# Gated cross-attention block followed by a top-2 mixture-of-experts feed-forward layer

A Trainium2 kernel in raw Bass, and a series of changes to it. Each change is traced through the code, then its result is given.

The kernel runs five engine programs that synchronise only through semaphores. Attention over 8 token tiles runs as 32 pipelined steps: the tensor engine projects, transposes and multiplies, while Scalar, Vector and GpSimd evacuate, normalise, apply the softmax and round. The feed-forward part runs as 24 units: units 0 to 5 and 22 to 23 apply the shared experts to the tiles of `xs`, and units 6 to 21 process 31 expert blocks of 128 rows, in pairs with one left for unit 21, read from `zbuf` through the table in `bbase`. Expert results are scattered to `ybuf`, reloaded into `yg`, weighted by `coef` and added into `xs` before the store. `link` makes the Vector engine wait on `dchain` for its own previous result, and counters such as `hid_done`, `out_done` and `y_out` order the engines and the DMAs.

## The inputs

The reference program's inputs, by name, type and shape:

~~~text
x: float32 [16, 64, 256]
ctx_2048: float32 [16, 64, 256]
g_xattn: float32 [1]
g_ffn: float32 [1]
L0_xattn_ln_w: float32 [256]
L0_xattn_ln_b: float32 [256]
L0_xattn_wq: float32 [2048, 256]
L0_xattn_wq_scale: float32 []
L0_xattn_q_in_scale: float32 [256]
L0_xattn_wqx: float32 [2048, 256]
L0_xattn_wqx_scale: float32 []
L0_xattn_qx_in_scale: float32 [256]
L0_xattn_wk: float32 [1024, 256]
L0_xattn_wk_scale: float32 []
L0_xattn_k_in_scale: float32 [256]
L0_xattn_wv: float32 [1024, 256]
L0_xattn_wv_scale: float32 []
L0_xattn_v_in_scale: float32 [256]
L0_xattn_w_kv_x: float32 [2048, 256]
L0_xattn_qln_w: float32 [128]
L0_xattn_qln_b: float32 [128]
L0_xattn_kln_w: float32 [128]
L0_xattn_kln_b: float32 [128]
L0_xattn_qxln_w: float32 [128]
L0_xattn_qxln_b: float32 [128]
L0_xattn_kxln_w: float32 [128]
L0_xattn_kxln_b: float32 [128]
L0_xattn_wproj: float32 [256, 4096]
L0_xattn_proj_w_scale: float32 []
L0_xattn_proj_in_scale: float32 []
L0_xattn_proj_smooth: float32 [4096]
L0_ffn_router_w: float32 [16, 256]
L0_ffn_router_bias: float32 [16]
L0_ffn_Wu: float32 [16, 256, 128]
L0_ffn_Wg: float32 [16, 256, 128]
L0_ffn_Wd: float32 [16, 128, 256]
L0_ffn_Su: float32 [1, 256, 256]
L0_ffn_Sg: float32 [1, 256, 256]
L0_ffn_Sd: float32 [1, 256, 256]
~~~

## The kernel

This version passes the check below. Parts that the changes do not touch are left out, as marked.

~~~python
from contextlib import ExitStack
import numpy as np
import concourse.bass as bass
from concourse import mybir
F32 = mybir.dt.float32
F16 = mybir.dt.float16
BF16 = mybir.dt.bfloat16
U16 = mybir.dt.uint16
U32 = mybir.dt.uint32
ALU = mybir.AluOpType
ACT = mybir.ActivationFunctionType
AX = mybir.AxisListType
P = 128
NB, S, H = 16, 64, 256
TOK = NB * S
NT = TOK // P
HC = H // P
D = 128
NH, G = 16, 8
NE, TOPK, FE = 16, 2, 128
NSH = 2
NX = NE + NSH
EPS = 1e-5
FP8_MAX = 448.0
SCORE_SCALE = 1.0 / float(np.sqrt(D))
WKV_SCALE = 64.0
NROWV = 2 * NE + 8 + 2
CAP = TOK
SLOTS = NE * CAP
NBLK = 31
NPAIR = (NBLK + 1) // 2
ROW = H + 1
WE = 3 * H
TOPG = [(0, 6), (6, 7), (7, 8)]
POSG = [(0, 6), (6, 8)]
HOME = 7
ROWG = [(0, 6), (6, 7), (7, 8)]
FIRST = 6
NUNIT = NT + NPAIR
COL = {}
# ... lines 41 to 47 left out
NCOL = _n
BANKS = [("k", 0), ("q", 0), ("q", 1), ("v", 0),
# ... lines 50 to 52 left out
XORDER = ("k", "q", "v", "qx")
FOLDS = [(kind, b, c) for group in (BANKS[0:4], BANKS[4:8], BANKS[8:12], BANKS[12:16])
         for kind, b in group for c in range(2)]
NFOLD = len(FOLDS) // 4
BY_POOL = [5, 7, 9, 11]
ON_PE = [0]
# ... lines 59 to 64 left out
def live(n, back):
    return not isinstance(n, int) or 0 <= n - back < 4 * NT
def shared_tile(u):
    return u if u < FIRST else u - NPAIR if u >= FIRST + NPAIR else None
def parts(s):
    return range(min(2, NBLK - 2 * s))
def parts_of(u):
    return range(2) if shared_tile(u) is not None else parts(u - FIRST)
def landed(s):
    return 16 * sum(len(parts(r)) for r in range(s % 3, s + 1, 3))
# ... lines 75 to 84 left out
def build(nc, x, cols, rowc, ident, cen, tri, slot, ctxT, wkvN, wqN, wkN, wvN, wqxN, wpT, rwT, wffn, out):
    ctx = ExitStack()
    with ctx:
        def sb(name, shape, dt):
            return ctx.enter_context(nc.sbuf_tensor(name, shape, dt))
        def bank(name):
            return ctx.enter_context(nc.psum_tensor(name, [P, 512], F32))
        def sem(name):
            return ctx.enter_context(nc.semaphore(name))
        NU = 4
        NHT = NT // 2
        XW = 4 * HC * P
# ... lines 97 to 112 left out
        NW = {"k": G * D, "q": NH * D, "v": G * D, "qx": NH * D}
# ... lines 114 to 155 left out
        NLH = 12
# ... lines 157 to 196 left out
        zT = xT
        wup = [qT[:, i, :, :].rearrange("p h t -> p (h t)").rearrange("p (b o) -> p b o", b=2) for i in range(2)]
        yg = wp[:, :, :].rearrange("p h o -> p (h o)").bitcast(F32).rearrange("p (t k d) -> p t k d", t=NT, k=TOPK)
        rws = sb("rws", [P, HC, NE], F32)
        trif = sb("trif", [P, P], F32)
        trih = sb("trih", [P, P], F16)
        oneh = sb("oneh", [P, P], F16)
        slots = sb("slots", [P, NT * TOPK], U32)
        fill = sb("fill", [P, ROW], F32)
        chosen = sb("chosen", [P, NT, NE], F16)
        m8 = sb("m8", [P, NT, 8], F32)
        i8 = sb("i8", [P, NT, 8], U32)
        i8f = sb("i8f", [P, NT, 8], F32)
        rmax = sb("rmax", [P, NT], F32)
        rsum = sb("rsum", [P, NT], F32)
        etop = sb("etop", [P, NT, TOPK], F32)
        rank = sb("rank", [P, NT, TOPK], F32)
        coef = sb("coef", [P, NT, TOPK], F32)
        pos = sb("pos", [P, NT, TOPK], U32)
        count = sb("count", [P, NE], F32)
        nblk = sb("nblk", [P, NE], F32)
        lastb = sb("lastb", [P, NE], F32)
        below = sb("below", [P, 2, NE], F32)
        upto = sb("upto", [P, NE, NE], F16)
        bnum = sb("bnum", [P, 4], F32)
        bbase = sb("bbase", [P, 2], U32)
        bslot = sb("bslot", [P, NBLK], U32)
        zbuf = nc.dram_tensor("zbuf", [SLOTS + P, ROW], F32).ap()
        ybuf = nc.dram_tensor("ybuf", [TOPK * TOK, H], F32).ap()
        def fold_bank(j):
            if j >= NFOLD or j in (4, 5):
                return pv_ps[j % 2]
            return (headT_ps, probT_ps)[j % 2]
        def next_folds(n, i):
            if not isinstance(n, int) or n >= 3:
                return range(0)
            return range(NFOLD * (n + 1) + 2 * i, NFOLD * (n + 1) + 2 * i + 2)
        def low_on(engine, j):
            return len([i for i in range(j + 1) if (i in BY_POOL) == (engine == "pool")])
        fold_full = [reg1[:, 0:512], reg1[:, 512:1024]]
        def late_folds(n):
            return range(4, NFOLD) if isinstance(n, int) and n == 0 else range(0)
# ... lines 239 to 246 left out
        def col(name, c=0):
            a = COL[name][0] + c
            return colv[:, a:a + 1]
# ... lines 250 to 327 left out
        rexp_done = sem("rexp_done")
        mask_done = sem("mask_done")
        rank_done = sem("rank_done")
        pos_done = sem("pos_done")
        scattered = sem("scattered")
        table_done = sem("table_done")
        zb_ld = [sem(f"zb_ld{i}") for i in range(3)]
        idx_done = sem("idx_done")
        zbT_done = sem("zbT_done")
        zbT_evac = sem("zbT_evac")
        up_done = sem("up_done")
        silu_done = sem("silu_done")
        hid_done = sem("hid_done")
        down_done = sem("down_done")
        we_done = sem("we_done")
        out_done = sem("out_done")
        y_out = [sem(f"y_out{i}") for i in range(3)]
        yg_ld = [sem(f"yg_ld{t}") for t in range(NT)]
        y_ready = sem("y_ready")
        stored = sem("stored")
        up_ps = [proj_ps[0], headT_ps]
        down_ps = [score_ps, pv_ps[0]]
        zbT_ps = [out_ps, pv_ps[1]]
        route_ps = proj_ps[1][:, 0:NT * NE].rearrange("p (t e) -> p t e", e=NE)
        count_ps = proj_ps[1][:, NT * NE:(NT + 1) * NE]
        ZBANKS = [(proj_ps[0], 0, 2), (proj_ps[1], 2, 4), (proj_ps[0], 4, 6), (proj_ps[0], 6, 7), (out_ps, 7, 8)]
        def row_of(t, k):
            return zrow[0][:, t, k, :] if t < HOME else zrow[1][:, t - HOME, k, :]
        def logits_of(t0, t1):
            return route_ps[:, t0:t1, :] if t1 < NT else out_ps[:, H:H + NE].unsqueeze(1)
        block = ctx.enter_context(nc.Block())
        @block.sync
        def _(sp):
            for half in range(2):
                sp.dma_start(xs[:, half * NHT * H:(half + 1) * NHT * H].rearrange("p (t d) -> p t d", t=NHT),
                             x[half * NHT * P:(half + 1) * NHT * P, :].rearrange("(t p) d -> p t d", p=P))\
                  .then_inc(ld_x[half], 16)
            sp.wait_ge(ld_w["k"], 16)
            sp.dma_start(ctx_st.rearrange("p (c t) -> p c t", c=HC),
                         ctxT.rearrange("(c p) t -> p c t", p=P)).then_inc(ld_ctx, 16)
            sp.wait_ge(ld_w["q"], 16)
            sp.dma_start(wkv_st, wkvN).then_inc(ld_wkv, 16)
            sp.wait_ge(ld_wp, 16)
            sp.wait_ge(fill_ready, 1)
            sp.dma_start(zbuf.rearrange("(r p) w -> p r w", p=P),
                         fill[:, :].unsqueeze(1).to_broadcast([P, SLOTS // P + 1, ROW])).then_inc(fill_done, 16)
            sp.wait_ge(proj_done, 4 * NU * NT)
            for i in range(5):
                part = slice(0, NSH * WE) if i == 0 else slice((4 * i - 2) * WE, (4 * i + 2) * WE)
                sp.dma_start(wall[:, part], wffn[:, part]).then_inc(ld_we[i], 16)
            sp.wait_ge(table_done, 1)
            base = [sp.value_load(bbase[j:j + 1, 0:1], min_val=0, max_val=SLOTS) for j in range(2)]
            sp.wait_ge(fill_done, 16)
            sp.wait_ge(scattered, 16 * NT * TOPK)
            for s in range(NPAIR):
                if s >= 3:
                    sp.wait_ge(zbT_done, s - 2)
                    sp.wait_ge(idx_done, s - 2)
                for b in (range(1) if s == 0 else parts(s)):
                    sp.dma_start(zb[s % 3][:, b, :], zbuf[bass.ds(base[b], P), :]).then_inc(zb_ld[s % 3], 16)
                base = [sp.value_load(bbase[j:j + 1, 0:1], min_val=0, max_val=SLOTS)
                        for j in range(2 * s + 2, min(2 * s + 4, NBLK))]
            for i in range(3):
                sp.wait_ge(y_out[i], landed(max(range(i, NPAIR, 3))))
            yrows = ybuf.rearrange("(k t p) d -> t p k d", k=TOPK, t=NT)
            for t in range(NT):
                sp.dma_start(yg[:, t, :, :], yrows[t]).then_inc(yg_ld[t], 16)
            for t in range(NT):
                sp.wait_ge(y_ready, t + 1)
                sp.dma_start(out[t * P:(t + 1) * P, :], xs[:, t * H:(t + 1) * H]).then_inc(stored, 16)
            sp.wait_ge(stored, 16 * NT)
        @block.gpsimd
        def _(gp):
# ... lines 401 to 405 left out
            def inputs_over_scale(T):
                gp.wait_ge(xT_evac, 4)
                ge(gp, xgrid_done, T)
                gp.tensor_tensor(xin[:, :].rearrange("p (j c t) -> p j c t", j=4, c=HC),
                                 xT[:, :, bass.ds(T * P, P)].unsqueeze(1).to_broadcast([P, 4, HC, P]),
                                 sinv[:, :].rearrange("p (j c) -> p j c", j=4).unsqueeze(3)
                                 .to_broadcast([P, 4, HC, P]), ALU.mult).then_inc(xin_done, 1)
            for i, j in enumerate(BY_POOL):
                _, _, (high, low) = fold_source(j)
# ... lines 415 to 419 left out
            def context_halves():
# ... lines 421 to 424 left out
                gp.tensor_tensor(ctxl[:, :, :].rearrange("p c t -> p (c t)"), ctx_st, high, ALU.subtract)\
                  .then_inc(ctx_ready, 1)
            def chained(sem, ins, count):
                ins.then_inc(sem, 1)
                gp.wait_ge(sem, count)
            xin16 = xin[:, :].bitcast(F16)
            def inputs_big(T):
                gp.wait_ge(xmag_done, T + 1)
                gp.tensor_tensor(xin16, xin[:, :], xm[:, :], ALU.add).then_inc(xbig_done, 1)
            def inputs_grid(T):
                gp.wait_ge(xbig_done, T + 1)
                gp.tensor_tensor(xq[:, bass.ds(T * XW, XW)], xin16, xm[:, :], ALU.subtract).then_inc(xgrid_done, 1)
            def variance(n, x):
                gp.wait_ge(bn_done, n + 1)
                ge(gp, coef_done, n)
                gp.tensor_tensor(va[:, :], st[:, :, 2], epsc[:, x, :], ALU.add).then_inc(var_done, 1)
                gp.wait_ge(var_done, n + 1)
                gp.tensor_tensor(vw[:, :], va[:, :], newt[:, 0, :], ALU.mult).then_inc(achain, 1)
# ... lines 443 to 500 left out
            def round_values(w, u):
                gp.wait_ge(mag_done, w + 1)
                gp.tensor_tensor(ys[:, :], yv[:, :], ym[:, :], ALU.add).then_inc(big_done, 1)
                gp.wait_ge(big_done, w + 1)
                gp.wait_ge(op_done, w - 1)
                gp.tensor_tensor(catq[u % 2], ys[:, :], ym[:, :], ALU.subtract).then_inc(catq_done, 1)
            round_values(last - 3, 1)
            twin_rows(6, 7)
            normalise(last - 1, 1)
            scatter(0)
            scatter(1)
            for s in range(NPAIR):
                gp.wait_ge(out_done, FIRST + s + 1)
                gp.wait_ge(idx_done, s + 1)
                for b in parts(s):
                    gp.indirect_dma_start(ybuf, bass.IndirectOffsetOnAxis(bslot[:, 2 * s + b:2 * s + b + 1], 0),
                                          yb[s % 3][:, b, :], None, bounds_check=TOPK * TOK - 1,
                                          oob_is_err=False).then_inc(y_out[s % 3], 16)
        @block.scalar
        def _(act):
            act.dma_start(colv[:, :], cols).then_inc(ld_cols, 16)
            act.dma_start(idf[:, :], ident).then_inc(ld_small, 16)
            act.dma_start(cenf[:, :], cen).then_inc(ld_small, 16)
            act.dma_start(rowv[:, :], rowc).then_inc(ld_route, 16)
            act.dma_start(trif[:, :], tri).then_inc(ld_route, 16)
            act.dma_start(slots[:, :], slot).then_inc(ld_route, 16)
            act.dma_start(rws[:, :, :], rwT.rearrange("(c p) e -> p c e", p=P)).then_inc(ld_route, 16)
            act.wait_ge(ld_cols, 16)
            a = COL["g_x"][0]
            act.activation(th[:, :], colv[:, a:a + 2], ACT.Tanh).then_inc(tanh_done, 1)
            act.preload_act_table_set("natural_log_exp_and_others")
            def root(n, src, mid, dst):
                act.wait_ge(ln_in, n + 1)
                act.activation(mid, src, ACT.Ln).then_inc(ln_mid, 1)
                act.wait_ge(ln_mid, n + 1)
                act.activation(dst, mid, ACT.Exp, scale=-0.5).then_inc(ln_root, 1)
            act.wait_ge(ld_small, 32)
            act.activation(cenb[:, :], cenf[:, :], ACT.Copy)
            act.activation(idb0[:, :], idf[:, :], ACT.Copy).then_inc(cen_done, 1)
            act.wait_ge(prep_done, 1)
            root(0, tw[:, 0, :], tw[:, 1, :], tw[:, 2, :])
            def fold_high(j):
# ... lines 543 to 547 left out
                if j in BY_POOL:
                    i = BY_POOL.index(j)
                    ge(act, fold_pool, i - 1)
                    dst = fold_full[i % 2]
                act.activation(dst, src, ACT.Copy, scale=scale).then_inc(fold_hi, 1)
            for j in range(2):
                fold_high(j)
            act.wait_ge(xT0_done, 1)
            for c in range(HC):
                act.activation(xT[:, c, 0:P], proj_ps[1][:, c * P:(c + 1) * P], ACT.Identity,
                               scale=col("lnw", c), bias=col("lnb", c)).then_inc(xT0_evac, 1)
            def inputs_out(half):
                o = P if half == 0 else 0
                for c in range(HC):
                    act.wait_ge(xT_done, HC * half + c + 1)
                    act.activation(xT[:, c, half * 512 + o:half * 512 + 512], wide_ps[c][:, o:512], ACT.Identity,
                                   scale=col("lnw", c), bias=col("lnb", c)).then_inc(xT_evac, 1)
            inputs_out(0)
            for j in range(2, 4):
                fold_high(j)
            def evacuate(n, c, i):
                act.wait_ge(proj_done, 4 * n + i + 1)
                ge(act, headT_done, 3 * (n - 2) + i + 1)
                act.activation(raw[c % 2][i], proj_ps[i % 2][:, :], ACT.Copy).then_inc(proj_evac, 1)
            def values_out(t, c):
                n = NU * t + c
                act.wait_ge(proj_done, 4 * n + 4)
                ge(act, pv_done, n - 3)
                scale = col("s_v") if c < 2 else 1.0 / WKV_SCALE
                act.activation(vv[:, c, :], proj_ps[1][:, :], ACT.Copy, scale=scale).then_inc(v_full, 1)
            def roots(n):
                act.wait_ge(var_done, n + 1)
                act.activation(vl[:, :], va[:, :], ACT.Ln).then_inc(log_done, 1)
                act.wait_ge(log_done, n + 1)
                act.activation(r0[:, :], vl[:, :], ACT.Exp, scale=-0.5).then_inc(root_done, 1)
            def norm_bank0(n, c):
                act.wait_ge(coef_done, n + 1)
                for h in range(4):
                    r = raw[c % 2][0][:, h * D:(h + 1) * D]
                    ins = act.activation(r, r, ACT.Copy, scale=cw[:, h:h + 1])
                ins.then_inc(norm0_done, 1)
            def heads_out(n, c, i):
                kind, b = BANKS[4 * c + i]
# ... lines 591 to 599 left out
                act.activation(dst, ps[:, :].rearrange("p (h t) -> p h t", h=4), ACT.Identity,
                               scale=col(kind + "w"), bias=col(kind + "b")).then_inc(headT_evac, 1)
            def expo(w, s):
                act.wait_ge(sub_done, w + 1)
                act.activation(prob[s], prob[s], ACT.Exp, scale=SCORE_SCALE).then_inc(exp_done, 1)
            def prob_copy(w, s):
                act.wait_ge(probT_done, w + 1)
                ge(act, pv_done, w - 1)
                act.activation(probT[s], probT_ps[:, :], ACT.Copy).then_inc(prob_out, 1)
            def step(t, c):
                n, before = NU * t + c, (c - 1) % NU
# ... lines 611 to 653 left out
            def z_out(i):
                ps, t0, t1 = ZBANKS[i]
                act.wait_ge(z_done, i + 1)
                act.activation(zT[:, :, t0 * P:t1 * P].rearrange("p c (t o) -> p c t o", o=P),
                               ps[:, 0:(t1 - t0) * HC * P].rearrange("p (t c o) -> p c t o", c=HC, o=P),
                               ACT.Copy).then_inc(z_evac, 1)
            def router_exp():
                act.wait_ge(rexp_in, 1)
                act.activation(expd[:, :, :], expd[:, :, :], ACT.Exp).then_inc(rexp_done, 1)
# ... lines 663 to 669 left out
            def late_twins():
                act.wait_ge(rows_done, NT)
                act.activation(zrow[1][:, :, 1, 0:H], zrow[1][:, :, 0, 0:H], ACT.Copy).then_inc(twin_done, 1)
            def unit_silu(u):
                act.wait_ge(up_done, u + 1)
                ge(act, hid_done, u - 1)
                w = len(parts_of(u))
                act.activation(sil[u % 2].rearrange("p (b f) -> p b f", b=2)[:, 0:w, :],
                               up_ps[u % 2][:, :].rearrange("p (b m f) -> p b m f", b=2, m=2)[:, 0:w, 0, :],
                               ACT.Silu).then_inc(silu_done, 1)
            def block_rows(s):
                act.wait_ge(zbT_done, s + 1)
                ge(act, up_done, FIRST + s - 1)
                w = len(parts(s)) * HC * P
                act.activation(zTb[s % 2].rearrange("p b c t -> p (b c t)")[:, 0:w], zbT_ps[s % 2][:, 0:w],
                               ACT.Copy).then_inc(zbT_evac, 1)
            def block_weights(s):
                base = [NSH * WE + act.value_load(bbase[j:j + 1, 1:2], min_val=0, max_val=(NE - 1) * WE)
                        for j in range(2 * s, min(2 * s + 2, NBLK))]
                ge(act, up_done, FIRST + s - 1)
                for b in parts(s):
                    ins = act.activation(wup[s % 2][:, b, :], wall[:, bass.ds(base[b], 2 * H)], ACT.Copy)
                ins.then_inc(we_done, 1)
            last = NU * NT
            run_steps(act, step, {last - 3: lambda: row_root(0),
# ... lines 695 to 700 left out
            row_root(1)
            heads_out(last - 1, 3, 0)
            expo(last - 2, 0)
            heads_out(last - 1, 3, 1)
            heads_out(last - 1, 3, 2)
            rows_out(6)
            z_out(3)
            prob_copy(last - 2, 0)
            expo(last - 1, 1)
            act.preload_act_table_set("silu_and_others")
            unit_silu(0)
            prob_copy(last - 1, 1)
            unit_silu(1)
            act.preload_act_table_set("natural_log_exp_and_others")
            row_root(2)
            act.preload_act_table_set("silu_and_others")
            z_out(4)
            late_twins()
            for u in range(2, FIRST):
                unit_silu(u)
            act.wait_ge(table_done, 1)
            second = act.value_load(bbase[1:2, 0:1], min_val=0, max_val=SLOTS)
            act.wait_ge(fill_done, 16)
            act.wait_ge(scattered, 16 * NT * TOPK)
            act.dma_start(zb[0][:, 1, :], zbuf[bass.ds(second, P), :]).then_inc(zb_ld[0], 16)
            for i in range(1, 5):
                act.wait_ge(ld_we[i], 16)
            for i in range(2):
                block_weights(i)
                block_rows(i)
            for u in range(FIRST, NUNIT):
                unit_silu(u)
                if u - FIRST + 2 < NPAIR:
                    block_weights(u - FIRST + 2)
                    block_rows(u - FIRST + 2)
            act.preload_act_table_set("natural_log_exp_and_others")
            router_exp()
        @block.tensor
        def _(pe):
            def fold(j):
                kind, b, c = FOLDS[j]
                if kind == "vx":
                    return
                before = None if j < 2 or j in (4, 5) else j - 4 if 6 <= j < 10 else j - 2
                if before in BY_POOL:
                    pe.wait_ge(fold_hi, before + 1)
                elif before is not None:
                    ge(pe, fold_lo, low_on("dve", before))
                pe.wait_ge(ld_wkv if kind == "kx" else ld_w[kind], 16)
                m = cenf if kind == "kx" else idb0 if kind == "v" else cenb
                for h in range(4):
                    mm = pe.matmul(fold_bank(j)[:, h * D:(h + 1) * D],
                                   wraw[kind][:, 4 * b + h, c * P:c * P + P], m[:, :], start=True, stop=True)
                mm.then_inc(fold_done, 1)
            pe.wait_ge(ld_small, 32)
# ... lines 756 to 773 left out
            def project(t, c, i):
                kind, b = BANKS[4 * c + i]
                n = NU * t + c
                if i == 1:
                    ge(pe, v_full, n)
                else:
                    ge(pe, proj_evac, 3 * n + (0, 0, 1, 2)[i])
                ps = proj_ps[i % 2][:, :]
                first = isinstance(t, int) and t == 0
                if first:
                    j = FOLDS.index((kind, b, 1))
                    pe.wait_ge(fold_lo, low_on("dve", j))
                    ge(pe, fold_pool, low_on("pool", j))
                k = 0
                if kind in ("kx", "vx"):
                    if first:
                        pe.wait_ge(ctx_ready, 1)
                    o = (G * D if kind == "vx" else 0) + 512 * b
                    for a, w in ((ctxh, wkvh), (ctxh, wkvl), (ctxl, wkvh)):
                        for ch in range(HC):
                            lhs = a[:, ch, bass.ds(t * P, P)]
                            mm = pe.matmul(ps, lhs, w[:, ch, o:o + 512], start=(k == 0), stop=(k == 5))
                            k += 1
                else:
                    j = XORDER.index(kind)
                    pe.wait_ge(xgrid_done, t + 1)
                    for ch in range(HC):
                        lhs = xq[:, bass.ds(t * XW + (j * HC + ch) * P, P)]
                        for w in (whi, wlo):
                            mm = pe.matmul(ps, lhs, w[kind][:, ch, 512 * b:512 * b + 512],
                                           start=(k == 0), stop=(k == 3))
                            k += 1
                mm.then_inc(proj_done, 1)
            def head_transposes(n, c, i):
                pe.wait_ge((norm0_done, norm1_done, norm2_done)[i], n + 1)
                if i == 1:
                    ge(pe, sub_done, n)
                else:
                    ge(pe, headT_evac, 3 * n + (0, 0, 1)[i])
                ps = (headT_ps, score_ps, headT_ps)[i]
                for h in range(4):
                    if i > 0:
                        dst = ps[:, :].rearrange("p (g b h s) -> p g b h s", g=2, b=2, h=2)\
                            [:, h // 2, :, h % 2, :]
                    else:
                        dst = ps[:, h * P:(h + 1) * P]
                    mm = pe.transpose(dst, raw[c % 2][i][:, h * D:(h + 1) * D], idf[:, :])
                mm.then_inc(headT_done, 1)
# ... lines 822 to 835 left out
            def values(w, u):
                pe.wait_ge(prob_out, w + 1)
                pe.wait_ge(v_full, w + 1)
                if isinstance(w, int) and w == 0:
                    pe.wait_ge(fold_lo, low_on("dve", 4 * NFOLD - 1))
                ge(pe, y_done, w)
                pT = probT[u % 2]
                for g in range(4):
                    for b in range(2):
                        rows = slice(b * S, (b + 1) * S)
                        mm = pe.matmul(pv_ps[b][:, g * P:(g + 1) * P], vv[rows, u, g * D:(g + 1) * D],
                                       pT[rows, g * P:(g + 1) * P], start=True, stop=True)
                mm.then_inc(pv_done, 1)
            def output(w, u, tile):
                pe.wait_ge(catq_done, w + 1)
                if u == 0:
                    ge(pe, res_done, tile)
                for h in range(8):
                    mm = pe.matmul(out_ps[:, 0:H], catq[u % 2][:, h * P:(h + 1) * P], wp[:, 8 * u + h, :],
                                   start=(u == 0 and h == 0), stop=(u == NU - 1 and h == 7))
                mm.then_inc(op_done, 1)
# ... lines 857 to 898 left out
            def step(t, c):
                n, before = NU * t + c, (c - 1) % NU
                proj, heads, attend = live(n, 0), live(n, 1), live(n, 2)
                if proj:
                    project(t, c, 0)
                if isinstance(n, int) and n == 0:
                    input_transposes(1)
                for j in late_folds(n):
                    fold(j)
                for j in next_folds(n, 0):
                    fold(j)
                if live(n, 3):
                    prob_transposes(n - 3, (c - 3) % 2)
                if attend:
                    scores(n - 2, c % 2)
                if proj:
                    project(t, c, 1)
                for j in next_folds(n, 1):
                    fold(j)
                if live(n, 3):
                    values(n - 3, (c - 3) % NU)
                if live(n, 4) and proj:
                    output(n - 4, c, t - 1)
                if proj:
                    project(t, c, 2)
                for j in next_folds(n, 2):
                    fold(j)
                if heads:
                    head_transposes(n - 1, before, 0)
                if live(n, 4) and not proj:
                    output(n - 4, c, t - 1)
                if proj:
                    project(t, c, 3)
                for j in next_folds(n, 3):
                    fold(j)
                if heads:
                    head_transposes(n - 1, before, 1)
                if heads:
                    head_transposes(n - 1, before, 2)
                if isinstance(n, int) and n == 0:
                    pe.wait_ge(xT_evac, 2 * HC)
                if isinstance(n, int) and n == NU - 1:
                    pe.wait_ge(ld_wp, 16)
            for j in range(2, 4):
                fold(j)
            def unit_up(u, z, w):
                ge(pe, hid_done, u - 1)
                for b in parts_of(u):
# ... lines 947 to 1056 left out
        def _(ve):
            links = [0]
            def link(ins):
                links[0] += 1
                ins.then_inc(dchain, 1)
                ve.wait_ge(dchain, links[0])
            def newton(r, v, a, b):
# ... lines 1064 to 1155 left out
            def stats(n, c, i):
# ... lines 1157 to 1160 left out
                if i == 2:
                    ins.then_inc(bn_done, 1)
            def softmax_in(w, s):
                s3 = score_ps[:, :].rearrange("p (g t) -> p g t", t=S)
# ... lines 1165 to 1171 left out
            def softmax_sum(w, s):
                ve.wait_ge(exp_done, w + 1)
                ve.tensor_reduce(sm[:, :], prob[s].rearrange("p (g t) -> p g t", t=S), AX.X,
                                 ALU.add).then_inc(sum_done, 1)
                ve.wait_ge(sum_done, w + 1)
                ve.reciprocal(rinv[:, s, :], sm[:, :]).then_inc(rinv_done, 1)
            def over_smooth(w, u, y=yv):
                ve.wait_ge(pv_done, w + 1)
                y3 = y[:, :].rearrange("p (h t) -> p h t", t=P)
                for b in range(2):
                    ins = ve.tensor_tensor(y3[:, :, b * S:(b + 1) * S],
                                           pv_ps[b][:, :].rearrange("p (h t) -> p h t", t=S),
                                           smi[:, 8 * u:8 * u + 8].unsqueeze(2).to_broadcast([P, 8, S]),
                                           ALU.mult)
                ins.then_inc(y_done, 1)
            def quantise(w, u, y=yv, by_pool=False):
                ve.wait_ge(y_done, w + 1)
# ... lines 1189 to 1192 left out
            def residual(t):
# ... lines 1194 to 1197 left out
                ve.wait_ge(res_done, t + 1)
                ve.bn_stats(tst[:, bass.ds(t, 1), :].rearrange("p a b -> p (a b)"), xt).then_inc(rstat_done, 1)
            def step(t, c):
                n, before = NU * t + c, (c - 1) % NU
# ... lines 1202 to 1233 left out
            def route_constants():
                ve.wait_ge(ld_route, 64)
                ve.tensor_copy(trih[:, :], trif[:, :])
                ve.tensor_scalar(fill[:, H:ROW].bitcast(U32), slots[:, 0:1], float(TOPK * TOK), None,
                                 ALU.add).then_inc(fill_ready, 1)
                link(ve.tensor_tensor(upto[:, :, :], iota.unsqueeze(1).to_broadcast([P, NE, NE]),
                                      iota.unsqueeze(2).to_broadcast([P, NE, NE]), ALU.is_le))
            def rows_in(g):
# ... lines 1242 to 1245 left out
                link(ins)
                ve.tensor_scalar(tw[:, 0, t0:t1], var[:, t0:t1], EPS, None, ALU.add).then_inc(ln_in, 1)
            def rows_scale(g):
                r = slice(*ROWG[g])
# ... lines 1250 to 1258 left out
            def late_rows():
                ve.wait_ge(scale_done, 3)
                for t in range(HOME, NT):
                    ve.tensor_scalar(row_of(t, 0)[:, 0:H], xs[:, t * H:(t + 1) * H],
                                     tw[:, 2, t:t + 1], tn[:, 1, t:t + 1], ALU.mult, ALU.add).then_inc(rows_done, 1)
            def route_best(g):
                t0, t1 = TOPG[g]
# ... lines 1266 to 1273 left out
            def route_choice(g):
# ... lines 1275 to 1277 left out
                    ins = ve.max_index(i8[:, t, :], m8[:, t, :], biased[:, t, :])
                link(ins)
                link(ve.tensor_copy(i8f[:, r, :], i8[:, r, :]))
                link(ve.tensor_tensor(onehot[:, r, :, :], iota.unsqueeze(1).unsqueeze(1).to_broadcast(wide),
                                      i8f[:, r, 0:TOPK].unsqueeze(3).to_broadcast(wide), ALU.is_equal))
                ve.tensor_tensor(chosen[:, r, :], onehot[:, r, 0, :], onehot[:, r, 1, :], ALU.add).then_inc(mask_done, 1)
            def route_shift():
                link(ve.tensor_reduce(rmax[:, :], logits[:, :, :], AX.X, ALU.max))
                ve.tensor_tensor(expd[:, :, :], logits[:, :, :], rmax[:, :].unsqueeze(2).to_broadcast([P, NT, NE]),
                                 ALU.subtract).then_inc(rexp_in, 1)
            def route_weights():
                wide = [P, NT, TOPK, NE]
                ve.wait_ge(rexp_done, 1)
                link(ve.tensor_tensor(picked[:, :, :, :], onehot[:, :, :, :],
                                      expd[:, :, :].unsqueeze(2).to_broadcast(wide), ALU.mult))
                link(ve.tensor_reduce(etop[:, :, :], picked[:, :, :, :], AX.X, ALU.add))
                link(ve.tensor_reduce(rsum[:, :], etop[:, :, :], AX.X, ALU.add))
                link(ve.reciprocal(rsum[:, :], rsum[:, :]))
                link(ve.scalar_tensor_tensor(coef[:, :, :], etop[:, :, :], gate[:, 1:2],
                                             rsum[:, :].unsqueeze(2).to_broadcast([P, NT, TOPK]),
                                             ALU.mult, ALU.mult))
            def route_pos(g):
                t0, t1 = POSG[g]
                r, wide = slice(t0, t1), [P, t1 - t0, TOPK, NE]
                ve.wait_ge(rank_done, g + 1)
                link(ve.tensor_tensor(picked[:, r, :, :], onehot[:, r, :, :],
                                      route_ps[:, r, :].unsqueeze(2).to_broadcast(wide), ALU.mult))
                link(ve.tensor_reduce(rank[:, r, :], picked[:, r, :, :], AX.X, ALU.add))
                if t1 == NT:
                    link(ve.tensor_copy(count[:, :], count_ps))
                ve.scalar_tensor_tensor(pos[:, r, :], i8f[:, r, 0:TOPK], float(CAP),
                                        rank[:, r, :], ALU.mult, ALU.add).then_inc(pos_done, 1)
            def block_table():
                few = square.rearrange("p e f -> p (e f)")[:, 0:8 * NE].rearrange("p (e b) -> p e b", b=8)
                link(ve.tensor_tensor(few, count[:, :].unsqueeze(2).to_broadcast([P, NE, 8]),
                                      full.unsqueeze(1).to_broadcast([P, NE, 8]), ALU.is_gt))
                link(ve.tensor_reduce(nblk[:, :], few, AX.X, ALU.add))
                link(ve.tensor_tensor(square, upto[:, :, :], nblk[:, :].unsqueeze(1).to_broadcast([P, NE, NE]), ALU.mult))
                link(ve.tensor_reduce(lastb[:, :], square, AX.X, ALU.add))
                ve.tensor_scalar(below[:, 0, :], lastb[:, :], block_no, None, ALU.is_le)
                link(ve.scalar_tensor_tensor(below[:, 1, :], lastb[:, :], block_no, nblk[:, :], ALU.is_le, ALU.mult))
                link(ve.tensor_reduce(bnum[:, 0:2], below[:, :, :], AX.X, ALU.add))
                link(ve.tensor_scalar(bnum[:, 2:3], bnum[:, 1:2], -float(P), block_row, ALU.mult, ALU.add))
                link(ve.scalar_tensor_tensor(bnum[:, 3:4], bnum[:, 0:1], float(CAP), bnum[:, 2:3], ALU.mult, ALU.add))
                ve.tensor_scalar(bbase[:, 1:2], bnum[:, 0:1], float(NE - 1), float(WE), ALU.min, ALU.mult)
                ve.tensor_scalar(bbase[:, 0:1], bnum[:, 3:4], float(SLOTS), None, ALU.min).then_inc(table_done, 1)
            def unit_hidden(u):
                m = up_ps[u % 2][:, :].rearrange("p (b m f) -> p b m f", b=2, m=2)
                q, h = [a[u % 2].rearrange("p (b f) -> p b f", b=2) for a in (sil, hid)]
                ve.wait_ge(silu_done, u + 1)
                ge(ve, down_done, u - 1)
                w = len(parts_of(u))
                ve.tensor_tensor(h[:, 0:w, :], m[:, 0:w, 1, :], q[:, 0:w, :], ALU.mult).then_inc(hid_done, 1)
            def row_places(s):
                w = len(parts(s))
                ve.wait_ge(zb_ld[s % 3], landed(s))
                ve.tensor_copy(bslot[:, 2 * s:2 * s + w].unsqueeze(2), zb[s % 3][:, 0:w, H:ROW].bitcast(U32))\
                  .then_inc(idx_done, 1)
            def unit_out(u):
                ve.wait_ge(down_done, u + 1)
                t = shared_tile(u)
                if t is not None:
                    xt = xs[:, t * H:(t + 1) * H]
                    ve.scalar_tensor_tensor(xt, down_ps[u % 2][:, 0:H], gate[:, 1:2], xt, ALU.mult, ALU.add)\
                      .then_inc(out_done, 1)
                    return
                s = u - FIRST
                if s >= 3:
                    ve.wait_ge(y_out[s % 3], 32 * (s // 3))
                w = len(parts(s)) * H
                ve.tensor_copy(yb[s % 3].rearrange("p b d -> p (b d)")[:, 0:w], down_ps[u % 2][:, 0:w])\
                  .then_inc(out_done, 1)
            last = NU * NT
            run_steps(ve, step, {
# ... lines 1352 to 1369 left out
            quantise(last - 2, 2)
            quantise(last - 1, 3, xin)
            route_best(1)
            route_choice(1)
            residual(NT - 1)
            rows_in(2)
            unit_hidden(0)
            rows_scale(2)
            late_rows()
            index_words(1)
            unit_hidden(1)
            route_best(2)
            route_choice(2)
            unit_out(0)
            unit_hidden(2)
            route_pos(1)
            unit_out(1)
            block_table()
            unit_hidden(3)
            for u in range(4, FIRST + 1):
                unit_out(u - 2)
                unit_hidden(u)
            unit_out(FIRST - 1)
            route_shift()
            end = FIRST + NPAIR
            row_places(0)
            row_places(1)
            for u in range(FIRST + 1, end - 1):
                unit_out(u - 1)
                unit_hidden(u)
                row_places(u - FIRST + 1)
            unit_hidden(end - 1)
            unit_out(end - 2)
            unit_out(end - 1)
            for u in range(end, NUNIT):
                unit_hidden(u)
            for u in range(end, NUNIT):
                unit_out(u)
            route_weights()
            for t in range(NT):
                xt = xs[:, t * H:(t + 1) * H]
                ve.wait_ge(yg_ld[t], 16)
                for k in range(TOPK):
                    ins = ve.scalar_tensor_tensor(xt, yg[:, t, k, :], coef[:, t, k:k + 1], xt, ALU.mult, ALU.add)
                    if k == 0:
                        link(ins)
                ins.then_inc(y_ready, 1)
def kernel(**inputs):
    import concourse.bacc as bacc
    from concourse.bass_utils import run_bass_kernel_spmd as run
    v = {k: np.asarray(a) for k, a in inputs.items()}
    at = {k[len("L0_xattn_"):]: a for k, a in v.items() if k.startswith("L0_xattn_")}
    ff = {k[len("L0_ffn_"):]: a for k, a in v.items() if k.startswith("L0_ffn_")}
    def per_row(a):
        return np.ascontiguousarray(a.reshape(-1, P).T)
    def by_head(w):
        return w.reshape(-1, D, H).transpose(1, 0, 2).reshape(D, -1)
    def by_chunk(w):
        return w.reshape(HC, P, -1).transpose(1, 0, 2).reshape(P, -1)
    def everywhere(a):
        return np.broadcast_to(a.reshape(1, 1), (P, 1))
    cols = np.concatenate(
        [per_row(at[k]) for k in ("ln_w", "ln_b", "k_in_scale", "q_in_scale", "v_in_scale", "qx_in_scale",
                                  "qln_w", "kln_w", "qxln_w", "kxln_w", "qln_b", "kln_b", "qxln_b", "kxln_b",
                                  "proj_smooth")]
        + [everywhere(a) for a in (at["wq_scale"], at["wk_scale"], at["wqx_scale"], at["wv_scale"],
                                   at["proj_w_scale"], at["proj_in_scale"], v["g_xattn"], v["g_ffn"])], axis=1)
    rowc = np.concatenate([ff["router_bias"], np.arange(NE), P * np.arange(8)]).astype(np.float32)
    rowc = np.concatenate([np.broadcast_to(rowc[None, :], (P, NROWV - 2)),
                           np.arange(P, dtype=np.float32)[:, None], P * np.arange(P, dtype=np.float32)[:, None]], axis=1)
    tk = np.arange(NT * TOPK)
    slot = (tk % TOPK * TOK + tk // TOPK * P)[None, :] + np.arange(P)[:, None]
    def experts(we, ws):
        a = np.concatenate([ws[0].reshape(H, NSH, FE).transpose(1, 0, 2), we], axis=0)
        return a.reshape(NX, HC, P, FE).transpose(0, 2, 1, 3)
    wud = np.stack([experts(ff["Wu"], ff["Su"]), experts(ff["Wg"], ff["Sg"])], axis=3).reshape(NX, P, 2 * H)
    wffn = np.concatenate([wud, np.concatenate([ff["Sd"][0].reshape(NSH, FE, H), ff["Wd"]], axis=0)], axis=2)
    wffn = wffn.transpose(1, 0, 2).reshape(P, NX * WE)
    arrays = {
        "x": v["x"].reshape(TOK, H), "cols": cols, "rowc": rowc, "ident": np.eye(P, dtype=np.float32),
        "cen": np.eye(P, dtype=np.float32) - np.float32(1.0 / D),
        "tri": np.triu(np.ones((P, P), np.float32), 1), "slot": slot.astype(np.uint32),
        "ctxT": v["ctx_2048"].reshape(TOK, H).T,
        "wkvN": np.concatenate([by_head(at["w_kv_x"][:G * D]), by_chunk(at["w_kv_x"][G * D:].T)], axis=1),
        "wqN": by_head(at["wq"]), "wkN": by_head(at["wk"]), "wvN": by_head(at["wv"]),
        "wqxN": by_head(at["wqx"]), "wpT": at["wproj"].T, "rwT": ff["router_w"].T, "wffn": wffn,
    }
    nc = bacc.Bacc("TRN2", target_bir_lowering=False, num_devices=1)
    feed, args = {}, []
    for name, a in arrays.items():
        a = np.ascontiguousarray(a)
        feed["in_" + name] = a
        args.append(nc.dram_tensor("in_" + name, a.shape, mybir.dt.from_np(a.dtype), kind="ExternalInput").ap())
    args.append(nc.dram_tensor("out_y", (TOK, H), F32, kind="ExternalOutput").ap())
    build(nc, *args)
    r = run(nc, [feed], core_ids=[0])
    return r.results[0]["out_y"].reshape(NB, S, H)
~~~

## The check

Each version is built for the chip and then run in the instruction-level simulator with its race detector on. The run must end, and the outputs must be finite and agree with the reference within bounds. A version can fail by a data race (a PSUM bank conflict among them), a semaphore race, a deadlock, NaN or inf, wrong values, a read of memory that it has not written, or a refusal by the build. The simulator fills memory that was never written with NaN and refuses most reads of bytes that still belong to an earlier tile.

## Change 1, to the kernel above

~~~diff
--- before.py
+++ after.py
@@ -212,6 +212,7 @@
         etop = sb("etop", [P, NT, TOPK], F32)
         rank = sb("rank", [P, NT, TOPK], F32)
         coef = sb("coef", [P, NT, TOPK], F32)
+        coef_act = sb("coef_act", [P, NT], F32)
         pos = sb("pos", [P, NT, TOPK], U32)
         count = sb("count", [P, NE], F32)
         nblk = sb("nblk", [P, NE], F32)
@@ -343,6 +344,9 @@
         out_done = sem("out_done")
         y_out = [sem(f"y_out{i}") for i in range(3)]
         yg_ld = [sem(f"yg_ld{t}") for t in range(NT)]
+        weights_done = sem("weights_done")
+        first_done = sem("first_done")
+        second_in = sem("second_in")
         y_ready = sem("y_ready")
         stored = sem("stored")
         up_ps = [proj_ps[0], headT_ps]
@@ -516,6 +520,11 @@
                     gp.indirect_dma_start(ybuf, bass.IndirectOffsetOnAxis(bslot[:, 2 * s + b:2 * s + b + 1], 0),
                                           yb[s % 3][:, b, :], None, bounds_check=TOPK * TOK - 1,
                                           oob_is_err=False).then_inc(y_out[s % 3], 16)
+            for t in range(NT):
+                xt = xs[:, t * H:(t + 1) * H]
+                gp.wait_ge(first_done, t + 1)
+                gp.wait_ge(second_in, t + 1)
+                gp.tensor_tensor(xt, xt, yg[:, t, 0, :], ALU.add).then_inc(y_ready, 1)
         @block.scalar
         def _(act):
             act.dma_start(colv[:, :], cols).then_inc(ld_cols, 16)
@@ -720,6 +729,9 @@
                 unit_silu(u)
             act.wait_ge(table_done, 1)
             second = act.value_load(bbase[1:2, 0:1], min_val=0, max_val=SLOTS)
+            act.preload_act_table_set("natural_log_exp_and_others")
+            router_exp()
+            act.preload_act_table_set("silu_and_others")
             act.wait_ge(fill_done, 16)
             act.wait_ge(scattered, 16 * NT * TOPK)
             act.dma_start(zb[0][:, 1, :], zbuf[bass.ds(second, P), :]).then_inc(zb_ld[0], 16)
@@ -733,8 +745,11 @@
                 if u - FIRST + 2 < NPAIR:
                     block_weights(u - FIRST + 2)
                     block_rows(u - FIRST + 2)
-            act.preload_act_table_set("natural_log_exp_and_others")
-            router_exp()
+            act.wait_ge(weights_done, 1)
+            for t in range(NT):
+                act.wait_ge(yg_ld[t], 16)
+                act.activation(yg[:, t, 0, :], yg[:, t, 0, :], ACT.Copy, scale=coef_act[:, t:t + 1])\
+                   .then_inc(first_done, 1)
         @block.tensor
         def _(pe):
             def fold(j):
@@ -1385,12 +1400,16 @@
             route_pos(1)
             unit_out(1)
             block_table()
+            route_shift()
             unit_hidden(3)
-            for u in range(4, FIRST + 1):
+            for u in range(4, FIRST):
                 unit_out(u - 2)
                 unit_hidden(u)
+            unit_out(FIRST - 2)
+            route_weights()
+            ve.tensor_copy(coef_act[:, :], coef[:, :, 0]).then_inc(weights_done, 1)
+            unit_hidden(FIRST)
             unit_out(FIRST - 1)
-            route_shift()
             end = FIRST + NPAIR
             row_places(0)
             row_places(1)
@@ -1405,15 +1424,11 @@
                 unit_hidden(u)
             for u in range(end, NUNIT):
                 unit_out(u)
-            route_weights()
             for t in range(NT):
                 xt = xs[:, t * H:(t + 1) * H]
                 ve.wait_ge(yg_ld[t], 16)
-                for k in range(TOPK):
-                    ins = ve.scalar_tensor_tensor(xt, yg[:, t, k, :], coef[:, t, k:k + 1], xt, ALU.mult, ALU.add)
-                    if k == 0:
-                        link(ins)
-                ins.then_inc(y_ready, 1)
+                ve.scalar_tensor_tensor(xt, yg[:, t, 1, :], coef[:, t, 1:2], xt, ALU.mult, ALU.add)\
+                  .then_inc(second_in, 1)
 def kernel(**inputs):
     import concourse.bacc as bacc
     from concourse.bass_utils import run_bass_kernel_spmd as run
~~~

The softmax over the router logits and `route_weights` move earlier, weights for choice 0 are copied into `coef_act`, and the closing sum is divided among Scalar, Vector and GpSimd. Two things are to be checked: whether `unit_out`'s last writes to `xs` complete before the closing `scalar_tensor_tensor` reads them, and whether `coef_act` is complete when `weights_done` lets the Scalar engine read it.

`unit_out` writes `xs` for the shared units: `shared_tile` gives tiles 6 and 7 to units 22 and 23, the last two calls before the closing loop. Each call adds one to `out_done`. The closing `ve.scalar_tensor_tensor` waits only on `yg_ld[t]`. That load follows SP's waits on `y_out`, whose scatters follow `gp.wait_ge(out_done, FIRST + s + 1)`, at most 22 for `s` = 15, which names units 0 to 21. The reads of tiles 6 and 7 therefore have no wait covering units 22 and 23. `route_weights`, with its links, now stands ahead of both writes, and the loop holds no `link`.

`coef` is closed by `link` before the copy into `coef_act`, and that copy alone increments `weights_done`, so the Scalar engine's wait for 1 covers it.

The Trainium skill's "VectorE: DVE Perf Modes" says queue order does not make a same-engine read-after-write safe, yet one intervening operation removed the stale read it measured. Seven stand between here, so by that measurement the race on `xs` breaks the check's rule rather than a chip.

Verdict: it fails with a data race.

Result: the version failed with a data race.

~~~text
RaceCondition: Single-core race (core 0)
READ(xs) without proper synchronization with prior op WRITE(xs) which is DVE instruction #812, but this READ is only synchronized with DVE instructions through #811.
Prior Instruction I-5687 : DVE TensorScalarPtr wait:S[down_done]>=23 out=[dt.float32@xs_set+1536:[[2048, 128], [1, 256]]] in=[dt.float32@score_ps_set:[[512, 128], [1, 256]], dt.float32@gate_set+1:[[3, 128], [1, 1]], dt.float32@xs_set+1536:[[2048, 128], [1, 256]]] op0=AluOpType.mult reverse0=False op1=AluOpType.add reverse1=False apply_transpose=False is_tensor_scalar_addr=False is_scalar_tensor_tensor=True is_tensor_tensor_scan=False negate_second_output=False  update:S[out_done]++1
[cut]
~~~

## Change 2, to the kernel above

~~~diff
--- before.py
+++ after.py
@@ -343,6 +343,9 @@
         out_done = sem("out_done")
         y_out = [sem(f"y_out{i}") for i in range(3)]
         yg_ld = [sem(f"yg_ld{t}") for t in range(NT)]
+        weights_done = sem("weights_done")
+        first_done = sem("first_done")
+        second_in = sem("second_in")
         y_ready = sem("y_ready")
         stored = sem("stored")
         up_ps = [proj_ps[0], headT_ps]
@@ -516,6 +519,11 @@
                     gp.indirect_dma_start(ybuf, bass.IndirectOffsetOnAxis(bslot[:, 2 * s + b:2 * s + b + 1], 0),
                                           yb[s % 3][:, b, :], None, bounds_check=TOPK * TOK - 1,
                                           oob_is_err=False).then_inc(y_out[s % 3], 16)
+            for t in range(NT):
+                xt = xs[:, t * H:(t + 1) * H]
+                gp.wait_ge(first_done, t + 1)
+                gp.wait_ge(second_in, t + 1)
+                gp.tensor_tensor(xt, xt, yg[:, t, 0, :], ALU.add).then_inc(y_ready, 1)
         @block.scalar
         def _(act):
             act.dma_start(colv[:, :], cols).then_inc(ld_cols, 16)
@@ -720,6 +728,9 @@
                 unit_silu(u)
             act.wait_ge(table_done, 1)
             second = act.value_load(bbase[1:2, 0:1], min_val=0, max_val=SLOTS)
+            act.preload_act_table_set("natural_log_exp_and_others")
+            router_exp()
+            act.preload_act_table_set("silu_and_others")
             act.wait_ge(fill_done, 16)
             act.wait_ge(scattered, 16 * NT * TOPK)
             act.dma_start(zb[0][:, 1, :], zbuf[bass.ds(second, P), :]).then_inc(zb_ld[0], 16)
@@ -733,8 +744,11 @@
                 if u - FIRST + 2 < NPAIR:
                     block_weights(u - FIRST + 2)
                     block_rows(u - FIRST + 2)
-            act.preload_act_table_set("natural_log_exp_and_others")
-            router_exp()
+            act.wait_ge(weights_done, 1)
+            for t in range(NT):
+                act.wait_ge(yg_ld[t], 16)
+                act.activation(yg[:, t, 0, :], yg[:, t, 0, :], ACT.Copy, scale=coef[:, t, 0:1])\
+                   .then_inc(first_done, 1)
         @block.tensor
         def _(pe):
             def fold(j):
@@ -1293,9 +1307,9 @@
                 link(ve.tensor_reduce(etop[:, :, :], picked[:, :, :, :], AX.X, ALU.add))
                 link(ve.tensor_reduce(rsum[:, :], etop[:, :, :], AX.X, ALU.add))
                 link(ve.reciprocal(rsum[:, :], rsum[:, :]))
-                link(ve.scalar_tensor_tensor(coef[:, :, :], etop[:, :, :], gate[:, 1:2],
-                                             rsum[:, :].unsqueeze(2).to_broadcast([P, NT, TOPK]),
-                                             ALU.mult, ALU.mult))
+                ve.scalar_tensor_tensor(coef[:, :, :], etop[:, :, :], gate[:, 1:2],
+                                        rsum[:, :].unsqueeze(2).to_broadcast([P, NT, TOPK]),
+                                        ALU.mult, ALU.mult).then_inc(weights_done, 1)
             def route_pos(g):
                 t0, t1 = POSG[g]
                 r, wide = slice(t0, t1), [P, t1 - t0, TOPK, NE]
@@ -1385,12 +1399,15 @@
             route_pos(1)
             unit_out(1)
             block_table()
+            route_shift()
             unit_hidden(3)
-            for u in range(4, FIRST + 1):
+            for u in range(4, FIRST):
                 unit_out(u - 2)
                 unit_hidden(u)
+            unit_out(FIRST - 2)
+            route_weights()
+            unit_hidden(FIRST)
             unit_out(FIRST - 1)
-            route_shift()
             end = FIRST + NPAIR
             row_places(0)
             row_places(1)
@@ -1405,15 +1422,13 @@
                 unit_hidden(u)
             for u in range(end, NUNIT):
                 unit_out(u)
-            route_weights()
+            ve.wait_ge(weights_done, 1)
+            ve.wait_ge(out_done, NUNIT)
             for t in range(NT):
                 xt = xs[:, t * H:(t + 1) * H]
                 ve.wait_ge(yg_ld[t], 16)
-                for k in range(TOPK):
-                    ins = ve.scalar_tensor_tensor(xt, yg[:, t, k, :], coef[:, t, k:k + 1], xt, ALU.mult, ALU.add)
-                    if k == 0:
-                        link(ins)
-                ins.then_inc(y_ready, 1)
+                ve.scalar_tensor_tensor(xt, yg[:, t, 1, :], coef[:, t, 1:2], xt, ALU.mult, ALU.add)\
+                  .then_inc(second_in, 1)
 def kernel(**inputs):
     import concourse.bacc as bacc
     from concourse.bass_utils import run_bass_kernel_spmd as run
~~~

The router's exponential and `route_weights` move earlier, and the closing sum is divided among Scalar, Vector and GpSimd, with `weights_done` now incremented by the write of `coef`. Two things are to be checked: whether every read of `coef` and `xs` in the closing loops follows a wait covering its writer, and whether `router_exp` and `route_weights` can each finish without waiting on the other's later work.

`coef` has one writer, the last instruction of the single `route_weights` call, which carries `.then_inc(weights_done, 1)`. The Scalar engine reads `coef[:, t, 0:1]` after `act.wait_ge(weights_done, 1)`, and the Vector engine reads `coef[:, t, 1:2]` after its own wait for 1. `unit_out` runs once for each of units 0 to 23, so `ve.wait_ge(out_done, NUNIT)` at 24 includes units 22 and 23, the writers of `xs` tiles 6 and 7. GpSimd adds tile `t` only at `first_done` and `second_in` of `t + 1`, when both terms are written.

On the Vector engine `block_table` and `route_shift` precede `unit_hidden(3)`, and `route_weights` stands behind `unit_hidden(5)` and `unit_out(4)`. Ahead of `router_exp` the Scalar engine runs `unit_silu(5)`, which asks for `hid_done` 4, as does `unit_up` for unit 5; `unit_hidden(3)` gives it. `unit_hidden(5)` asks for `silu_done` 6, from that same `unit_silu(5)`. Then `table_done` and `rexp_in` are already signalled, so the exponential needs nothing from behind `route_weights`.

Verdict: it passes the check.

Result: the version passed the check.

## Change 3, on top of change 2

~~~diff
--- before.py
+++ after.py
@@ -212,6 +212,7 @@
         etop = sb("etop", [P, NT, TOPK], F32)
         rank = sb("rank", [P, NT, TOPK], F32)
         coef = sb("coef", [P, NT, TOPK], F32)
+        coef_act = sb("coef_act", [P, NT], F32)
         pos = sb("pos", [P, NT, TOPK], U32)
         count = sb("count", [P, NE], F32)
         nblk = sb("nblk", [P, NE], F32)
@@ -747,7 +748,7 @@
             act.wait_ge(weights_done, 1)
             for t in range(NT):
                 act.wait_ge(yg_ld[t], 16)
-                act.activation(yg[:, t, 0, :], yg[:, t, 0, :], ACT.Copy, scale=coef[:, t, 0:1])\
+                act.activation(yg[:, t, 0, :], yg[:, t, 0, :], ACT.Copy, scale=coef_act[:, t:t + 1])\
                    .then_inc(first_done, 1)
         @block.tensor
         def _(pe):
@@ -1307,9 +1308,9 @@
                 link(ve.tensor_reduce(etop[:, :, :], picked[:, :, :, :], AX.X, ALU.add))
                 link(ve.tensor_reduce(rsum[:, :], etop[:, :, :], AX.X, ALU.add))
                 link(ve.reciprocal(rsum[:, :], rsum[:, :]))
-                ve.scalar_tensor_tensor(coef[:, :, :], etop[:, :, :], gate[:, 1:2],
-                                        rsum[:, :].unsqueeze(2).to_broadcast([P, NT, TOPK]),
-                                        ALU.mult, ALU.mult).then_inc(weights_done, 1)
+                link(ve.scalar_tensor_tensor(coef[:, :, :], etop[:, :, :], gate[:, 1:2],
+                                             rsum[:, :].unsqueeze(2).to_broadcast([P, NT, TOPK]),
+                                             ALU.mult, ALU.mult))
             def route_pos(g):
                 t0, t1 = POSG[g]
                 r, wide = slice(t0, t1), [P, t1 - t0, TOPK, NE]
@@ -1406,6 +1407,7 @@
                 unit_hidden(u)
             unit_out(FIRST - 2)
             route_weights()
+            ve.tensor_copy(coef_act[:, :], coef[:, :, 0]).then_inc(weights_done, 1)
             unit_hidden(FIRST)
             unit_out(FIRST - 1)
             end = FIRST + NPAIR
~~~

The Scalar engine now takes its scale from a new buffer `coef_act`, a copy of choice 0's weights, and `weights_done` moves from the write of `coef` to that copy. Two things are to be checked: whether `coef` is complete before the `tensor_copy` reads it, and whether the waits on `weights_done` still cover every later read of `coef` and `coef_act`.

The write of `coef` in `route_weights` is now wrapped in `link`, which adds one to `dchain` on that instruction and then runs `ve.wait_ge(dchain, links[0])`. `ve.tensor_copy(coef_act[:, :], coef[:, :, 0])` is the next Vector instruction, issued behind that wait. All 16 weights per partition are therefore in `coef` before the copy takes the 8 of choice 0.

`weights_done` receives one increment, from the copy, and both waits on it ask for 1. The Scalar engine passes `act.wait_ge(weights_done, 1)` only when `coef_act` is complete, and its loop takes `scale=coef_act[:, t:t + 1]` from there. The Vector engine reads `coef[:, t, 1:2]` in the closing loop; the `dchain` wait already covers that write, and its own wait for `weights_done` at 1 names an instruction behind it. GpSimd's closing loop reads neither buffer, only `xs` and `yg`. `ve.wait_ge(out_done, NUNIT)` still asks for all 24 unit results before `xs` is read, so each reader in the closing loops follows its writer.

Verdict: it passes the check.

Result: the version passed the check.

## Change 4, to the kernel above

~~~diff
--- before.py
+++ after.py
@@ -716,8 +716,12 @@
             act.preload_act_table_set("silu_and_others")
             z_out(4)
             late_twins()
-            for u in range(2, FIRST):
+            for u in range(2, FIRST - 1):
                 unit_silu(u)
+            act.preload_act_table_set("natural_log_exp_and_others")
+            router_exp()
+            act.preload_act_table_set("silu_and_others")
+            unit_silu(FIRST - 1)
             act.wait_ge(table_done, 1)
             second = act.value_load(bbase[1:2, 0:1], min_val=0, max_val=SLOTS)
             act.wait_ge(fill_done, 16)
@@ -1385,12 +1389,15 @@
             route_pos(1)
             unit_out(1)
             block_table()
+            route_shift()
             unit_hidden(3)
-            for u in range(4, FIRST + 1):
+            for u in range(4, FIRST):
                 unit_out(u - 2)
                 unit_hidden(u)
+            unit_out(FIRST - 2)
+            route_weights()
+            unit_hidden(FIRST)
             unit_out(FIRST - 1)
-            route_shift()
             end = FIRST + NPAIR
             row_places(0)
             row_places(1)
@@ -1405,7 +1412,6 @@
                 unit_hidden(u)
             for u in range(end, NUNIT):
                 unit_out(u)
-            route_weights()
             for t in range(NT):
                 xt = xs[:, t * H:(t + 1) * H]
                 ve.wait_ge(yg_ld[t], 16)
~~~

`route_shift` and `route_weights` move earlier on the Vector engine, and the Scalar engine gains a `router_exp` call before `unit_silu(FIRST - 1)` while keeping the one at its end. Two things are to be checked: whether the closing `router_exp` rewrites `expd` only after `route_weights` has read it, and whether the early wait on `rexp_in` can be met before `unit_silu(FIRST - 1)` is needed.

`route_weights` reads `expd` in its first product, and `link` holds the Vector engine until that product completes; `unit_hidden(6)` and later units are issued behind it. The closing `router_exp` stands after `unit_silu(23)`, whose `ge(act, hid_done, u - 1)` asks for 22, through `unit_hidden(21)`. The second exponential thus rewrites `expd` after it has been read, and raises `rexp_done` to 2 when the wait for 1 is long met.

`route_shift`, which increments `rexp_in`, stands ahead of `unit_hidden(3)`. Before the early `router_exp` the Scalar engine runs up to `unit_silu(4)`, which asks for `hid_done` 3, from the still earlier `unit_hidden(2)`. `unit_hidden(5)` is the first to need `unit_silu(5)`, and it is issued behind `route_shift`.

For `xs` tiles 6 and 7 the closing loop now serves alone: the Trainium skill's "PSUM — Partial Sum Buffer" gives VectorE a strict FIFO queue, and `link(ins)` at `t` = 0 waits for an instruction queued behind `unit_out(23)`. Each read follows its write.

Verdict: it passes the check.

Result: the version passed the check.

## Change 5, on top of change 4

~~~diff
--- before.py
+++ after.py
@@ -716,14 +716,13 @@
             act.preload_act_table_set("silu_and_others")
             z_out(4)
             late_twins()
-            for u in range(2, FIRST - 1):
+            for u in range(2, FIRST):
                 unit_silu(u)
+            act.wait_ge(table_done, 1)
+            second = act.value_load(bbase[1:2, 0:1], min_val=0, max_val=SLOTS)
             act.preload_act_table_set("natural_log_exp_and_others")
             router_exp()
             act.preload_act_table_set("silu_and_others")
-            unit_silu(FIRST - 1)
-            act.wait_ge(table_done, 1)
-            second = act.value_load(bbase[1:2, 0:1], min_val=0, max_val=SLOTS)
             act.wait_ge(fill_done, 16)
             act.wait_ge(scattered, 16 * NT * TOPK)
             act.dma_start(zb[0][:, 1, :], zbuf[bass.ds(second, P), :]).then_inc(zb_ld[0], 16)
@@ -737,8 +736,6 @@
                 if u - FIRST + 2 < NPAIR:
                     block_weights(u - FIRST + 2)
                     block_rows(u - FIRST + 2)
-            act.preload_act_table_set("natural_log_exp_and_others")
-            router_exp()
         @block.tensor
         def _(pe):
             def fold(j):
~~~

The early `router_exp` moves behind `unit_silu(FIRST - 1)` and the `value_load` of `second`, and the call at the end of the Scalar engine's program is removed. Two things are to be checked: whether `table_done` and `rexp_in` are signalled before the Vector engine blocks on `rexp_done`, and whether `expd` holds its exponential whenever `route_weights` reads it.

`block_table` ends in `.then_inc(table_done, 1)` and `route_shift` in `.then_inc(rexp_in, 1)`, and both are issued ahead of `unit_hidden(3)`. `route_weights`, which blocks on `rexp_done`, stands behind `unit_hidden(5)` and `unit_out(4)`. On the Scalar engine `unit_silu(5)` now precedes both waits. It asks for `up_done` 6 and `hid_done` 4, and `unit_up` for unit 5 also asks for `hid_done` 4; the fourth increment is `unit_hidden(3)`, ahead of `route_weights`. `unit_hidden(5)` asks for `silu_done` 6, which `unit_silu(5)` gives before the Scalar engine reaches `act.wait_ge(table_done, 1)`. No wait here points at work behind `route_weights`.

`expd` is written by `route_shift`, replaced in place by one `router_exp`, and read by one `route_weights`. The activation waits for `rexp_in` at 1 and increments `rexp_done` when it completes; the reader waits for `rexp_done` at 1. The preloads select the exponential's table set before the call and the Silu set after it, ahead of `unit_silu(FIRST)`. The weights are therefore computed from finished exponentials.

Verdict: it passes the check.

Result: the version passed the check.

## Change 6, on top of change 2

~~~diff
--- before.py
+++ after.py
@@ -1422,8 +1422,7 @@
                 unit_hidden(u)
             for u in range(end, NUNIT):
                 unit_out(u)
-            ve.wait_ge(weights_done, 1)
-            ve.wait_ge(out_done, NUNIT)
+            route_weights()
             for t in range(NT):
                 xt = xs[:, t * H:(t + 1) * H]
                 ve.wait_ge(yg_ld[t], 16)
~~~

A second `route_weights` call replaces the Vector engine's waits on `weights_done` and `out_done` ahead of the closing loop. Two things are to be checked: whether the Scalar engine's reads of `coef`, released by `weights_done` at 1, are ordered against every write of `coef`, and whether the closing `scalar_tensor_tensor` reads `coef` and `xs` only after their last writes complete.

The Scalar engine's `act.wait_ge(weights_done, 1)` is met by the first `route_weights` call, behind `unit_out(FIRST - 2)`. The second call, behind `unit_out(23)`, writes all of `coef` again and raises `weights_done` to 2. The read `scale=coef[:, t, 0:1]` is unordered against that second write.

On the Vector engine the links inside the second call wait for instructions queued behind `unit_out(23)`, so `xs` is settled. The final write of `coef` carries only `.then_inc(weights_done, 1)`, and no Vector wait on that semaphore remains. The next instruction, the closing `ve.scalar_tensor_tensor` for `t` = 0, waits on `yg_ld[0]`, which rests on `out_done` up to 22, earlier than this write, and reads `coef[:, 0, 1:2]`.

Writer and reader are neighbours on one queue, so this pair races whatever the Scalar engine's progress. Both calls compute equal weights from the same `onehot` and `expd`, so a chip's stale read would return the same number; only the check's rule is broken, by a data race on `coef`.

Verdict: it fails with a data race.

Result: the version failed with a data race.

~~~text
RaceCondition: Single-core race (core 0)
READ(coef) without proper synchronization with prior op WRITE(coef) which is DVE instruction #817, but this READ is only synchronized with DVE instructions through #816.
Prior Instruction I-5697 : DVE TensorScalarPtr wait:S[dchain]>=68 out=[dt.float32@coef_set:[[16, 128], [1, 16]]] in=[dt.float32@etop_set:[[16, 128], [1, 16]], dt.float32@gate_set+1:[[3, 128], [1, 1]], dt.float32@rsum_set:[[8, 128], [1, 8], [0, 2]]] op0=AluOpType.mult reverse0=False op1=AluOpType.mult reverse1=False apply_transpose=False is_tensor_scalar_addr=False is_scalar_tensor_tensor=True is_tensor_tensor_scan=False negate_second_output=False  update:S[weights_done]++1
[cut]
~~~

## Change 7, on top of change 2

~~~diff
--- before.py
+++ after.py
@@ -212,6 +212,7 @@
         etop = sb("etop", [P, NT, TOPK], F32)
         rank = sb("rank", [P, NT, TOPK], F32)
         coef = sb("coef", [P, NT, TOPK], F32)
+        coef_act = sb("coef_act", [P, NT], F32)
         pos = sb("pos", [P, NT, TOPK], U32)
         count = sb("count", [P, NE], F32)
         nblk = sb("nblk", [P, NE], F32)
@@ -747,7 +748,7 @@
             act.wait_ge(weights_done, 1)
             for t in range(NT):
                 act.wait_ge(yg_ld[t], 16)
-                act.activation(yg[:, t, 0, :], yg[:, t, 0, :], ACT.Copy, scale=coef[:, t, 0:1])\
+                act.activation(yg[:, t, 0, :], yg[:, t, 0, :], ACT.Copy, scale=coef_act[:, t:t + 1])\
                    .then_inc(first_done, 1)
         @block.tensor
         def _(pe):
@@ -1406,6 +1407,7 @@
                 unit_hidden(u)
             unit_out(FIRST - 2)
             route_weights()
+            ve.tensor_copy(coef_act[:, :], coef[:, :, 0]).then_inc(weights_done, 1)
             unit_hidden(FIRST)
             unit_out(FIRST - 1)
             end = FIRST + NPAIR
@@ -1422,8 +1424,6 @@
                 unit_hidden(u)
             for u in range(end, NUNIT):
                 unit_out(u)
-            ve.wait_ge(weights_done, 1)
-            ve.wait_ge(out_done, NUNIT)
             for t in range(NT):
                 xt = xs[:, t * H:(t + 1) * H]
                 ve.wait_ge(yg_ld[t], 16)
~~~

A `tensor_copy` after `route_weights` fills a new `coef_act` for the Scalar engine and also increments `weights_done`, and the Vector engine's waits on `weights_done` and `out_done` before the closing loop go. Two things are to be checked: whether `weights_done` reaching 1 means `coef_act` has been written, and whether reads of `coef` and `xs` on the Vector engine still follow completed writes.

The write of `coef` in `route_weights` carries `.then_inc(weights_done, 1)`, and the new copy carries a second increment. The value 1 that `act.wait_ge(weights_done, 1)` asks for is reached by the write of `coef` and says nothing of `coef_act`. That wait stands behind `unit_silu(23)`, late in the Scalar program.

`ve.tensor_copy(coef_act[:, :], coef[:, :, 0])` is issued directly behind the write of `coef`. That write is not wrapped in `link`, so it adds nothing to `dchain`; the last `dchain` wait reaches no further than the reciprocal into `rsum`, and the copy has no wait of its own. The Trainium skill's "VectorE: DVE Perf Modes" states that two consecutive Vector operations without a semaphore can read stale data, so the copy races with its producer on a chip too.

The closing loop also reads `xs` tiles 6 and 7 behind units 22 and 23 with no `out_done` wait. The copy stands between `unit_out(4)` and `unit_hidden(6)`, long before that loop, so the data race on `coef` is met first.

Verdict: it fails with a data race.

Result: the version failed with a data race.

~~~text
RaceCondition: Single-core race (core 0)
READ(coef) without proper synchronization with prior op WRITE(coef) which is DVE instruction #759, but this READ is only synchronized with DVE instructions through #758.
Prior Instruction I-5550 : DVE TensorScalarPtr wait:S[dchain]>=64 out=[dt.float32@coef_set:[[16, 128], [1, 16]]] in=[dt.float32@etop_set:[[16, 128], [1, 16]], dt.float32@gate_set+1:[[3, 128], [1, 1]], dt.float32@rsum_set:[[8, 128], [1, 8], [0, 2]]] op0=AluOpType.mult reverse0=False op1=AluOpType.mult reverse1=False apply_transpose=False is_tensor_scalar_addr=False is_scalar_tensor_tensor=True is_tensor_tensor_scan=False negate_second_output=False  update:S[weights_done]++1
Current Instruction I-5551 : DVE TensorCopy out=[dt.float32@coef_act_set:[[8, 128], [1, 8]]] in=[dt.float32@coef_set:[[16, 128], [2, 8]]]  update:S[weights_done]++1
~~~

## Change 8, on top of change 2

~~~diff
--- before.py
+++ after.py
@@ -1427,8 +1427,11 @@
             for t in range(NT):
                 xt = xs[:, t * H:(t + 1) * H]
                 ve.wait_ge(yg_ld[t], 16)
-                ve.scalar_tensor_tensor(xt, yg[:, t, 1, :], coef[:, t, 1:2], xt, ALU.mult, ALU.add)\
-                  .then_inc(second_in, 1)
+                for k in range(TOPK):
+                    ins = ve.scalar_tensor_tensor(xt, yg[:, t, k, :], coef[:, t, k:k + 1], xt, ALU.mult, ALU.add)
+                    if k == 0:
+                        link(ins)
+                ins.then_inc(y_ready, 1)
 def kernel(**inputs):
     import concourse.bacc as bacc
     from concourse.bass_utils import run_bass_kernel_spmd as run
~~~

The Vector engine's closing loop again adds both choices' rows into `xs` and increments `y_ready`, while the Scalar and GpSimd closing loops stay as they are. Two things are to be checked: whether GpSimd's waits on `second_in` have an increment to meet them, and whether the Vector engine's reads of `yg[:, t, 0, :]` are ordered against the Scalar engine's in-place scaling.

GpSimd's closing loop asks for `first_done` and `second_in` at `t + 1`. The `.then_inc(second_in, 1)` stood on the Vector instruction that the diff replaces; the new one increments `y_ready`. `second_in` stays at 0 against a wait for 1, so GpSimd would stand at tile 0 for ever.

The row `yg[:, 0, 0, :]`, laid over the storage of `wp`, is read by the Vector engine at `k` = 0 after `ve.wait_ge(yg_ld[t], 16)`. The Scalar engine reads and overwrites the same row in place after `weights_done` at 1 and `yg_ld[0]` at 16. One load releases both. The Vector read increments `dchain`, which `link` awaits on the Vector engine itself; the Scalar write increments `first_done`, which GpSimd awaits. Neither engine waits for the other's access, and if the scaling lands first, the row is weighted twice.

This conflict arises at tile 0, once both engines stand at their closing loops and `yg_ld[0]` reaches 16, whereas a deadlock shows only when every engine has run out of work. The data race on the `wp` storage is met first.

Verdict: it fails with a data race.

Result: the version failed with a data race.

~~~text
RaceCondition: Single-core race (core 0)
WRITE(wp_sb) without proper synchronization with prior op READ(wp_sb) which is DVE instruction #813, but this WRITE is only synchronized with DVE instructions through #808.
Prior Instruction I-5691 : DVE TensorScalarPtr wait:S[yg_ld0]>=16 out=[dt.float32@xs_set:[[2048, 128], [1, 256]]] in=[dt.float32@wp_sb_set:[[4096, 128], [1, 256]], dt.float32@coef_set:[[16, 128], [1, 1]], dt.float32@xs_set:[[2048, 128], [1, 256]]] op0=AluOpType.mult reverse0=False op1=AluOpType.add reverse1=False apply_transpose=False is_tensor_scalar_addr=False is_scalar_tensor_tensor=True is_tensor_tensor_scan=False negate_second_output=False  update:S[dchain]++1
[cut]
~~~
